# A change to a kernel

A Trainium2 kernel in raw Bass. Each change is traced through the code before it is run; then its result is given, and at the end why.

## The inputs

From the reference program:

~~~python
kernel_name = 'mk_adj_ffn_d1_adj_r2_e00a68'
~~~

The reference program's inputs, by name, type and shape:

~~~text
x: float32 [10000, 128]
adj: float32 [10000, 10000]
L0_gnn_item_feat: float32 [10000, 128]
L0_gnn_W_item: float32 [128, 128]
L0_gnn_b_item: float32 [128]
L0_gnn_W_user: float32 [128, 128]
L0_gnn_b_user: float32 [128]
L0_ffn_gate_w: float32 [128, 8]
L0_ffn_gate_b: float32 [8]
L0_ffn_w1: float32 [8, 128, 512]
L0_ffn_b1: float32 [8, 512]
L0_ffn_w2: float32 [8, 512, 128]
L0_ffn_b2: float32 [8, 128]
~~~

## The kernel

This version passes the check below. Parts that the changes do not touch are left out, as marked.

~~~python
import concourse.bass as bass
from concourse import mybir
from contextlib import ExitStack
P = 128
T = 10000
N = 10000
D = 128
E = 8
F = 512
FC = F // P
C = 1563
EPS = 1e-5
U = 500
NB = T // U
TP = 125
TJ = U // TP
PARTED = [slice(0, 112), slice(112, TP)]
KT = N // P
REST = N - KT * P
CT = 2
# ... lines 21 to 26 stand in the diff
RS = 3 * STACK
HT = 4
IT = 3
UNITS = 1 + (KT - CT) // HT
def unit_tiles(k):
    return (0, CT) if k == 0 else (CT + (k - 1) * HT, HT) if k < UNITS else (KT, 1)
def unit_of(c):
    return (c + 1) // 2 if c < FULL else UNITS
ROWS = 112
# ... lines 36 to 43 left out
SOON = 4
# ... lines 45 to 47 left out
SEQ = ([x for e in range(SOON) for x in units(e, (0, 1))] + [x for e in range(SOON) for x in units(e, (2, 3))]
# ... lines 49 to 53 left out
NS = 2
NEAR = 2 * SOON
HR = 2
# ... lines 57 to 59 left out
YT = 4
PROB, TOKEN, XN, W = 128, 129, 130, 258
NATS = 4
NOWHERE = 1 << 20
TURN = D + E
# ... lines 65 to 70 left out
def build(nc, adj_main, adj_rest, x, x_t, item_t, const, weights, w1, w2, out):
    f32, f32r, bf16, i32 = mybir.dt.float32, mybir.dt.float32r, mybir.dt.bfloat16, mybir.dt.int32
    ALU, ACT, AX = mybir.AluOpType, mybir.ActivationFunctionType, mybir.AxisListType.X
    slots = nc.dram_tensor("slots", (EMPTY + TAIL, W), f32, kind="Internal").ap()
# ... lines 75 to 77 left out
    def rows_at(first, n):
        rows = slots[bass.ds(first, n * ROWS), :] if type(first) is not int else slots[first:first + n * ROWS, :]
# ... lines 80 to 85 left out
    def program(ctx, cst, wgt):
        def pb(name):
            return ctx.enter_context(nc.psum_tensor(name, [P, 512], f32))
        def sem(name):
            return ctx.enter_context(nc.semaphore(name))
        def sb(name, shape, dt=f32):
            return ctx.enter_context(nc.sbuf_tensor(name, shape, dt))
        w1r_0 = sb("w1r0", [P, F])
        w2r_0 = sb("w2r0", [P, FC, D])
        early = sb("early", [P, max(IT * HT * P, max(GROUPS) * W)])
        itm = [early[:, i * HT * P:(i + 1) * HT * P] for i in range(IT)]
        fill = early[0:ROWS, 0:max(GROUPS) * W].rearrange("p (k w) -> p k w", w=W)
        pay = [sb(f"pay{i}", [TP, TJ, W]) for i in range(2)]
        xt = sb("xt", [P, U])
        rt = sb("rt", [P, U])
        turn = sb("turn", [P, TURN])
        ones_b = sb("ones_b", [P, P], bf16)
        warm = sb("warm", [P, 1])
        tri_b = sb("tri_b", [P, P], bf16)
        eps = sb("eps", [P, 1])
        st2 = sb("st2", [TP, TJ, 6])
# ... lines 107 to 112 stand in the diff
        esum = sb("esum", [TP, TJ])
        rsum = sb("rsum", [TP, TJ])
        prob = sb("prob", [TP, TJ, E])
        cand = sb("cand", [TP, TJ, E])
# ... lines 117 to 120 left out
        before = sb("before", [TP, TJ, E])
# ... lines 122 to 129 left out
        first = sb("first", [1, SOON])
# ... lines 131 to 133 left out
        with ExitStack() as streaming:
            def sb(name, shape, dt=f32):
                return streaming.enter_context(nc.sbuf_tensor(name, shape, dt))
            h_hi = sb("h_hi", [P, (KT + 1) * D], f32r)
            h_lo = sb("h_lo", [P, KT * D], f32r)
            raw = [sb(f"raw{i}", [P, CT * U]) for i in range(RAW)]
            a_hi = [sb(f"a_hi{i}", [P, CT * U], f32r) for i in range(SPLIT)]
            a_lo = [sb(f"a_lo{i}", [P, CT * U], f32r) for i in range(SPLIT)]
            raw_rest = sb("raw_rest", [RS, U])
            a_rest = sb("a_rest", [RS, U], f32r)
            h_sum = [sb(f"h_sum{i}", [P, HT * D]) for i in range(2)]
            xin = [sb(f"xin{i}", [TP, TJ, D]) for i in range(2)]
            st1 = sb("st1", [TP, TJ, 6])
            mv1 = sb("mv1", [TP, TJ, 2])
            std1 = sb("std1", [TP, TJ])
            rstd1 = sb("rstd1", [TP, TJ])
            xn1 = sb("xn1", [TP, TJ, D])
            xn1t = sb("xn1t", [P, U])
        GC = max(GROUPS) * ROWS
        with ExitStack() as serving:
            def sb(name, shape, dt=f32):
                return serving.enter_context(nc.sbuf_tensor(name, shape, dt))
            w1r, w2r, w1h, w1l, w2h, w2l = [w1r_0], [w2r_0], [], [], [], []
            for i in range(WR):
                if i >= 1:
                    w1r.append(sb(f"w1r{i}", [P, F]))
                    w2r.append(sb(f"w2r{i}", [P, FC, D]))
                w1h.append(sb(f"w1h{i}", [P, F], f32r))
                w1l.append(sb(f"w1l{i}", [P, F], f32r))
                w2h.append(sb(f"w2h{i}", [P, NS, D], f32r))
                w2l.append(sb(f"w2l{i}", [P, NS, D], f32r))
            yt = [sb(f"yt{i}", [P, GC]) for i in range(2)]
            nat_a = [sb(f"nat_a{i}", [ROWS, NATA, W]) for i in range(NATS)]
# ... lines 167 to 170 left out
            nat_b = [sb(f"nat_b{i}", [ROWS, BLOCKS - NATA, W]) for i in range(NATS)]
            hr = [sb(f"hr{i}", [P, FC, GC]) for i in range(HR)]
            hh = [sb(f"hh{i}", [P, NS, GC], f32r) for i in range(HR)]
            hl = [sb(f"hl{i}", [P, NS, GC], f32r) for i in range(HR)]
# ... lines 175 to 188 left out
        downs = pb("downs")
        acc = [a[:, 0:U] for a in acc]
        ps_r = [t[0:TP, 0:TJ // 2 * TURN].rearrange("p (j w) -> p j w", w=TURN) for t in turned]
        ps_l = turned[1][0:TP, 384:448]
        ps_x1 = users[:, 0:U]
# ... lines 194 to 196 left out
        ps_y = downs[:, 0:GC]
        ps_o = [t[0:ROWS, :].rearrange("p (k d) -> p k d", d=D) for t in turned]
        zeroed, empty_set, fill_set = sem("zeroed"), sem("empty_set"), sem("fill_set")
        carried, tail_ready = sem("carried"), sem("tail_ready")
        raw_full = [sem(f"raw_full{i}") for i in range(RAW)]
        rest_full = sem("rest_full")
        itm_full = [sem(f"itm_full{i}") for i in range(IT)]
        x_full = [sem(f"x_full{i}") for i in range(2)]
        hi_ready, lo_ready, chunk_done, user_added = sem("hi_ready"), sem("lo_ready"), sem("chunk_done"), sem("user_added")
        h_made, hhi_ready, hlo_ready = sem("h_made"), sem("hhi_ready"), sem("hlo_ready")
        st1_ready, mv1_ready, std1_ready, rstd1_ready = sem("st1_ready"), sem("mv1_ready"), sem("std1_ready"), sem("rstd1_ready")
        xn1_ready, xn1_turned, xn1t_ready = sem("xn1_ready"), sem("xn1_turned"), sem("xn1t_ready")
        relu_ready, x1t_ready, x1_turned, x1_ready = sem("relu_ready"), sem("x1t_ready"), sem("x1_turned"), sem("x1_ready")
# ... lines 210 to 220 stand in the diff
        nat_full = [[sem(f"nat_full{i}{g}") for g in range(G)] for i in range(NATS)]
        whi_ready, wlo_ready, x_turned = sem("whi_ready"), sem("wlo_ready"), sem("x_turned")
        xh_ready, xl_ready, up_made, relu_done = sem("xh_ready"), sem("xl_ready"), sem("up_made"), sem("relu_done")
        hh_ready, hl_ready, down_made, yt_ready = sem("hh_ready"), sem("hl_ready"), sem("down_made"), sem("yt_ready")
        y_turned, res_ready = sem("y_turned"), sem("res_ready")
        y_stored = [sem(f"y_stored{i}") for i in range(YT)]
        flagging, bad_counted = sem("flagging"), sem("bad_counted")
        written = [sem(f"written{i}") for i in range(NATS)]
        tabled, pages_early, tails_soon = sem("tabled"), sem("pages_early"), sem("tails_soon")
        TABLE_STEPS = 8
        ALL = NB * CHUNKS
        ident = cst[:, IDENT:IDENT + P]
        def blocks(e, body):
            for u in range(NB):
                body(u, u % 2)
        def order(u, c):
            return u * FULL + c
        def columns(s):
            return SEQ[s][3] * ROWS
        def finished(s):
            return [] if s == 3 else [s - 3] if s < NEAR else [s - 3, s - 2] if s == NEAR else [s - 2]
        def landed(e, g):
            return sum(16 * (GROUPS[g] // PAIR if o < SOON else 1) for o in range(e % NATS, e + 1, NATS))
        def freed(u, c, ring):
            v, b = divmod(order(u, c) - ring, FULL)
            return v * CHUNKS + b + 1
# ... lines 247 to 253 stand in the diff
                    sp.wait_ge(h_made, k - IT + 1)
                sp.dma_start(itm[k % IT][:, 0:n * P], item_t[:, at * P:(at + n) * P]).then_inc(itm_full[k % IT], 16)
            def body(u, par):
                first = type(u) is int and u == 0
                if not (type(u) is int and u < 2):
                    sp.wait_ge(xn1_ready, u - 1)
                for c in range(FULL):
                    if c == (4 if first else 0):
                        for p in PARTED:
                            sp.dma_start(xin[par][p], x_v[u, p]).then_inc(x_full[par], 16)
# ... lines 264 to 270 stand in the diff
                    n = order(u, c)
                    if n >= RAW:
                        sp.wait_ge(lo_ready, freed(u, c, RAW))
                    row, at = c * CT // PER_ROW, c * CT % PER_ROW
                    sp.dma_start(raw[n % RAW][:], adj_main[u, row, :, at * U:(at + CT) * U]).then_inc(raw_full[n % RAW], 16)
                    if c == 10:
                        if first:
                            sp.wait_ge(zeroed, 1)
                        else:
                            sp.wait_ge(lo_ready, u * CHUNKS)
# ... lines 281 to 284 left out
                    if u == NB - 1:
# ... lines 286 to 290 left out
                    if u == NB - 2 and c == 16:
# ... lines 292 to 301 left out
            def store_x1(v):
                sp.wait_ge(x1_ready, v + 1)
                for p in PARTED:
                    sp.dma_start(out_v[v, p], pay[v % 2][p, :, 0:D]).then_inc(x1_stored[v % 2], 16)
# ... lines 306 to 310 left out
            def load_w(e):
# ... lines 312 to 315 left out
                elif e >= 1:
                    sp.wait_ge(chunk_done, ALL - CHUNKS + RAW_PAST[e])
# ... lines 318 to 334 left out
            def store_y(s):
                e, _, b, k = SEQ[s]
# ... lines 337 to 343 left out
            for i in range(2):
                sp.wait_ge(scattered[i], 16 * TJ * (NB // 2 - i))
            sp.wait_ge(chunk_done, ALL - CHUNKS + NAT_PAST)
            for e in range(SOON):
                load_pairs(e, (0, 1))
            store_x1(NB - 1)
# ... lines 350 to 358 left out
            sp.wait_ge(scattered[1], 16 * TJ * NB // 2)
# ... lines 360 to 380 left out
        def _(act):
            def h_high(k):
                act.wait_ge(h_added, k + 1)
                at, n = unit_tiles(k)
                rows = P if k < UNITS else RS
                nc.scalar.activation(h_hi[0:rows, at * D:(at + n) * D], h_sum[k % 2][0:rows, 0:n * D], ACT.Copy).then_inc(hhi_ready, 1)
            def split_high(u, c):
                n = order(u, c)
# ... lines 389 to 394 stand in the diff
                if u >= 1:
                    act.wait_ge(chunk_done, u * CHUNKS)
                nc.scalar.activation(a_rest[:], raw_rest[:], ACT.Copy).then_inc(hi_ready, 1)
            def relu(v, par):
                act.wait_ge(chunk_done, (v + 1) * CHUNKS)
                if not (type(v) is int and v == 0):
                    act.wait_ge(x1_turned, v)
                nc.scalar.activation(rt[:], acc[par], ACT.Relu, bias=wgt[:, BUSER:BUSER + 1]).then_inc(relu_ready, 1)
            def std_1(u):
                act.wait_ge(mv1_ready, u + 1)
                nc.scalar.activation(std1[:], mv1[:, :, 1], ACT.Sqrt, bias=eps[0:TP, :]).then_inc(std1_ready, 1)
            def std_2(v):
                act.wait_ge(mv2_ready, v + 1)
                nc.scalar.activation(std2[:], mv2[:, :, 1], ACT.Sqrt, bias=eps[0:TP, :]).then_inc(std2_ready, 1)
            def copy_xn1t(u):
                act.wait_ge(xn1_turned, u + 1)
                if not (type(u) is int and u == 0):
                    act.wait_ge(user_added, u)
                nc.scalar.activation(xn1t[:], ps_x1, ACT.Copy).then_inc(xn1t_ready, 1)
            def copy_x1(v, par):
                act.wait_ge(x1_turned, v + 1)
                if v >= 2:
                    act.wait_ge(scattered[par], v // 2 * (16 * TJ))
                    act.wait_ge(x1_stored[par], v // 2 * 32)
# ... lines 419 to 438 stand in the diff
                    if c == (17 if u < NB - 1 else 15):
# ... lines 440 to 446 stand in the diff
                    if c == (26 if u < NB - 1 else 20) and not first:
                        exp_(u - 1)
                round_rest(u)
            def w_high(e):
# ... lines 451 to 453 left out
                if e >= WR:
                    act.wait_ge(down_made, LAST[e - WR] + 1)
                else:
# ... lines 457 to 462 stand in the diff
            blocks(act, body)
            def x_high(s):
                n = columns(s)
                act.wait_ge(x_turned, s + 1)
                if s >= XR:
                    act.wait_ge(up_made, (s - XR + 1) * FC)
                nc.scalar.activation(xh[s % XR][:, 0:n], ps_x[:, 0:n], ACT.Copy).then_inc(xh_ready, 1)
            def relu_up(s, fs=range(FC)):
                e, n = SEQ[s][0], columns(s)
                if s >= HR and fs[0] == 0:
                    act.wait_ge(down_made, s - HR + 1)
# ... lines 474 to 480 stand in the diff
                                         bias=wgt[:, o:o + 1]).then_inc(relu_done, 1)
            def y_out(s):
                e, n = SEQ[s][0], columns(s)
# ... lines 484 to 487 left out
                nc.scalar.activation(yt[s % YT][:, 0:n], ps_y[:, 0:n], ACT.Identity, bias=wgt[:, B2 + e:B2 + e + 1],
                                     accum_out=ysum[:, s:s + 1]).then_inc(yt_ready, 1)
            v = NB - 1
# ... lines 491 to 513 left out
        @block.vector
        def _(dve):
            def gate_turn():
                nc.vector.tensor_copy(turn[:, 0:D], ident)
# ... lines 518 to 527 stand in the diff
                dve.wait_ge(consts_in, 16)
                gate_turn()
                nc.vector.tensor_copy(tri_b[:], cst[:, TRI:TRI + P])
                nc.vector.tensor_copy(tok[:], cst[0:TP, TOK0:TOK0 + TJ])
            def h_add(k):
                dve.wait_ge(h_made, k + 1)
                _, n = unit_tiles(k)
                rows = P if k < UNITS else RS
                bias = wgt[0:rows, BITEM:BITEM + D].unsqueeze(1).to_broadcast([rows, n, D])
                nc.vector.tensor_tensor(h_sum[k % 2][0:rows, 0:n * D].rearrange("p (k d) -> p k d", d=D),
                                        ps_h[k % 2][0:rows, 0:n * D].rearrange("p (k d) -> p k d", d=D), bias, ALU.add).then_inc(h_added, 1)
            def h_low(k):
                dve.wait_ge(hhi_ready, k + 1)
                if k < UNITS:
                    at, n = unit_tiles(k)
                    nc.vector.tensor_tensor(h_lo[:, at * D:(at + n) * D], h_sum[k % 2][:, 0:n * D], h_hi[:, at * D:(at + n) * D].bitcast(f32),
                                            ALU.subtract).then_inc(hlo_ready, 1)
                else:
                    low = h_hi[2 * STACK:RS, KT * D:]
# ... lines 547 to 554 stand in the diff
                dve.wait_ge(hi_ready, (u + 1) * CHUNKS)
                low = a_rest[STACK:2 * STACK, :]
                nc.vector.tensor_tensor(low, raw_rest[STACK:2 * STACK, :], low.bitcast(f32), ALU.subtract).then_inc(lo_ready, 1)
            def stats_1(u, par):
                dve.wait_ge(x_full[par], (u // 2 + 1) * 32)
                for j in range(TJ):
                    last = nc.vector.bn_stats(st1[:, j, :], xin[par][:, j, :])
                last.then_inc(st1_ready, 1)
                wait_alone(dve, st1_ready, u + 1)
                for j in range(TJ):
                    last = nc.vector.bn_aggr(mv1[:, j, :], st1[:, j, :])
                last.then_inc(mv1_ready, 1)
            def norm_1(u, par):
# ... lines 568 to 573 stand in the diff
                    last = nc.vector.tensor_scalar(xn1[:, j, :], xin[par][:, j, :], mv1[:, j, 0:1], rstd1[:, j:j + 1],
                                                   ALU.subtract, ALU.mult)
                last.then_inc(xn1_ready, 1)
            def add_x1t(v):
# ... lines 578 to 580 left out
            def stats_2(v):
                dve.wait_ge(x1_ready, v + 1)
                for j in range(TJ):
                    last = nc.vector.bn_stats(st2[:, j, :], pay[v % 2][:, j, 0:D])
                last.then_inc(st2_ready, 1)
                wait_alone(dve, st2_ready, v + 1)
                for j in range(TJ):
                    last = nc.vector.bn_aggr(mv2[:, j, :], st2[:, j, :])
# ... lines 589 to 597 stand in the diff
                last.then_inc(xn2_ready, 1)
            def wide(a):
                return a.unsqueeze(2).to_broadcast([TP, TJ, E])
            steps = [0]
# ... lines 602 to 605 left out
            def gate_shift(v):
                steps[0] = 0
                gateb = wgt[0:TP, GATEB:GATEB + TJ * E].rearrange("p (j e) -> p j e", e=E)
                for i in range(2):
                    two = slice(2 * i, 2 * i + 2)
                    last = nc.vector.tensor_tensor(logit[:, two, :], ps_r[i][:, :, D:TURN],
                                                   rstd2[:, two].unsqueeze(2).to_broadcast([TP, TJ // 2, E]), ALU.mult)
                step(v, last)
                step(v, nc.vector.tensor_tensor(logit[:], logit[:], gateb, ALU.add))
                step(v, nc.vector.reduce_max(lmax[:], logit[:], AX))
                nc.vector.tensor_tensor(logit[:], logit[:], wide(lmax[:]), ALU.subtract).then_inc(shifted_ready, 1)
            def softmax(v):
# ... lines 618 to 620 left out
                step(v, nc.vector.tensor_tensor(prob[:], ex[:], wide(rsum[:]), ALU.mult))
                step(v, nc.vector.reduce_max(pay[v % 2][:, :, PROB], prob[:], AX))
            def choose(v):
                step(v, nc.vector.tensor_tensor(cand[:], prob[:], wide(pay[v % 2][:, :, PROB]), ALU.is_equal))
                step(v, nc.vector.tensor_tensor(cand[:], cand[:], cst[0:TP, REV:REV + TJ * E].rearrange("p (j e) -> p j e", e=E), ALU.mult))
                step(v, nc.vector.reduce_max(cmax[:], cand[:], AX))
            def count_rows(v):
                step(v, nc.vector.tensor_tensor(onehot[:], cand[:], wide(cmax[:]), ALU.is_equal))
                with nc.allow_low_precision(reason="counts of up to four are exact in bf16"):
# ... lines 630 to 635 left out
            def address(v):
                last = nc.vector.tensor_tensor(carry[:], carry[:], ps_l[:, 40:40 + E], ALU.add)
                if type(v) is int and v == NB - 1:
                    last.then_inc(carried, 1)
# ... lines 640 to 642 left out
                nc.vector.tensor_scalar(over[:], before[:], float(C), float(NOWHERE), ALU.is_ge, ALU.mult)
                step(v, nc.vector.tensor_tensor(where[:], before[:], cst[0:TP, EOFF:EOFF + TJ * E].rearrange("p (j e) -> p j e", e=E), ALU.add))
                step(v, nc.vector.tensor_tensor(where[:], where[:], over[:], ALU.add))
            def slots_of(v):
                nc.vector.tensor_copy(pay[v % 2][:].bitcast(i32)[:, :, TOKEN], tok[:])
                nc.vector.tensor_scalar(tok[:], tok[:], float(U), None, ALU.add)
                nc.vector.tensor_tensor(where[:], where[:], onehot[:], ALU.mult).then_inc(placed, 1)
# ... lines 650 to 662 left out
            def first_pairs():
                tstep(1, nc.vector.tensor_tensor(full[:], counts(0, SOON, PAIRS), table(PEND, SOON, PAIRS), ALU.is_ge))
                tstep(2, nc.vector.reduce_sum(first[:], full[:], AX))
                tstep(3, nc.vector.tensor_tensor(pair[:], table(TURNED, SOON, BLOCKS), first[:].unsqueeze(2).to_broadcast([1, SOON, BLOCKS]),
                                                 ALU.add))
            def wrap_pairs():
                for k in (4, 6):
                    tstep(k, nc.vector.tensor_scalar(wrap[:], pair[:], float(PAIRS), float(PAIRS), ALU.is_ge, ALU.mult))
                    tstep(k + 1, nc.vector.tensor_tensor(pair[:], pair[:], wrap[:], ALU.subtract))
            def soon_pages(blocks, ready):
                nc.vector.scalar_tensor_tensor(out=own[:, :, blocks], in0=pair[:, :, blocks], scalar=rows_of_pair,
                                               in1=table(HALF, SOON, BLOCKS)[:, :, blocks], op0=ALU.mult, op1=ALU.add)
                k = TABLE_STEPS if blocks.start == 0 else TABLE_STEPS + 1
                tstep(k, nc.vector.scalar_tensor_tensor(out=unused[:, 0:SOON, blocks], in0=pair[:, :, blocks], scalar=rows_of_pair,
                                                        in1=counts(0, SOON, blocks.stop - blocks.start), op0=ALU.mult, op1=ALU.is_ge))
                nc.vector.scalar_tensor_tensor(out=page_i[:, 0:SOON, blocks], in0=unused[:, 0:SOON, blocks], scalar=float(EMPTY),
                                               in1=own[:, :, blocks], op0=ALU.mult, op1=ALU.max).then_inc(ready, 1)
            def page_table():
                tstep(TABLE_STEPS + 3, nc.vector.tensor_tensor(unused[:, SOON:, :], table(PSTART, E, BLOCKS)[:, SOON:, :],
                                                               counts(SOON, E, BLOCKS), ALU.is_ge))
                nc.vector.scalar_tensor_tensor(out=page_i[:, SOON:, :], in0=unused[:, SOON:, :], scalar=float(EMPTY),
# ... lines 684 to 698 stand in the diff
                    elif first and c % 2 == 1 and (c + 3) // 2 <= UNITS:
                        h_add((c + 3) // 2)
                    if first and c == 9:
                        constants()
                    if c == (12 if first else 2):
                        stats_1(u, par)
                    at = STEADY if u < NB - 1 else FINAL
                    if c == at["norm_1"]:
                        norm_1(u, par)
                    if not first:
                        if c == at["add_x1t"]:
                            add_x1t(u - 1)
                        if c == at["stats_2"]:
                            stats_2(u - 1)
                        if c == at["norm_2"]:
                            rstd_2(u - 1)
                            norm_2(u - 1)
                        if c == at["gate"]:
                            gate_shift(u - 1)
                        if c == at["softmax"]:
                            softmax(u - 1)
                        if c == at["choose"]:
                            choose(u - 1)
                        if c == at["count_rows"]:
                            count_rows(u - 1)
# ... lines 724 to 728 left out
                            slots_of(u - 1)
                    if u == NB - 1:
                        if c == 27:
                            first_pairs()
# ... lines 733 to 740 stand in the diff
                dve.wait_ge(whi_ready, e + 1)
                nc.vector.tensor_tensor(w1l[i][:], w1r[i][:], w1h[i][:].bitcast(f32), ALU.subtract)
                nc.vector.tensor_tensor(w2l[i][:], w2r[i][:, 0:NS, :], w2h[i][:].bitcast(f32), ALU.subtract).then_inc(wlo_ready, 1)
            h_add(0)
            blocks(dve, body)
            def x_low(s):
                n = columns(s)
                dve.wait_ge(xh_ready, s + 1)
                nc.vector.tensor_tensor(xl[s % XR][:, 0:n], ps_x[:, 0:n], xh[s % XR][:, 0:n].bitcast(f32),
                                        ALU.subtract).then_inc(xl_ready, 1)
# ... lines 751 to 759 stand in the diff
                e, g, b, n = SEQ[s]
                dve.wait_ge(nat_full[e % NATS][g], landed(e, g))
                dve.wait_ge(y_turned, s + 1)
                rows = rows_of(e, b, n)
                for k in range(n):
                    row = rows[:, k, :]
                    last = nc.vector.scalar_tensor_tensor(out=row[:, 0:D], in0=ps_o[s % 2][:, k, :], scalar=row[:, PROB:PROB + 1],
# ... lines 767 to 779 stand in the diff
            gate_shift(v)
            norm_2(v)
            x_low(3)
            result(0)
            softmax(v)
            choose(v)
            count_rows(v)
# ... lines 787 to 790 left out
            x_low(4)
            soon_pages(slice(NATA, BLOCKS), tabled)
            page_table()
            for s in range(3, S):
                split_h(s)
                for e in range(SOON - 1, E):
                    if s == FIRST[e] - 2:
                        w_low(e)
                for t in finished(s):
                    result(t)
                if s + 2 < S:
                    x_low(s + 2)
# ... lines 803 to 805 left out
            nc.vector.tensor_scalar(yzero[:], ysum[:], 0.0, None, ALU.mult).then_inc(flagging, 1)
# ... lines 807 to 813 left out
        def _(pe):
            def make_h(k):
                if k < UNITS:
                    pe.wait_ge(itm_full[k % IT], (k // IT + 1) * 16)
                if k >= 2:
                    pe.wait_ge(h_added, k - 1)
                rows = P if k < UNITS else RS
                _, n = unit_tiles(k)
                for i in range(n):
                    items = itm[k % IT][:, i * P:(i + 1) * P] if k < UNITS else wgt[:, ITREST:ITREST + RS]
                    last = nc.tensor.matmul(ps_h[k % 2][0:rows, i * D:(i + 1) * D], items, wgt[:, WIT:WIT + D],
                                            start=(i == 0), stop=(i == n - 1))
                last.then_inc(h_made, 1)
# ... lines 827 to 838 stand in the diff
                    nc.tensor.matmul(acc[par], wh, lo, start=False, stop=False)
                    last = nc.tensor.matmul(acc[par], wl, hi, start=False, stop=False)
                last.then_inc(chunk_done, 1)
            def rest_product(u, par):
                if u == 0:
                    pe.wait_ge(hlo_ready, UNITS + 1)
                pe.wait_ge(lo_ready, (u + 1) * CHUNKS)
                nc.tensor.matmul(acc[par], h_hi[0:RS, KT * D:], a_rest[:], start=False, stop=True).then_inc(chunk_done, 1)
            def user_part(u, par):
                pe.wait_ge(xn1t_ready, u + 1)
                nc.tensor.matmul(acc[par], wgt[:, WUT:WUT + D], xn1t[:], start=False, stop=False).then_inc(user_added, 1)
            def turn_xn1(u):
                pe.wait_ge(xn1_ready, u + 1)
                for j in range(TJ):
                    last = nc.tensor.transpose(ps_x1[:, j * TP:(j + 1) * TP], xn1[:, j, :], ident[0:TP, 0:TP])
                last.then_inc(xn1_turned, 1)
            def turn_x1(v):
# ... lines 856 to 858 left out
                for j in range(TJ):
                    last = nc.tensor.matmul(ps_r[j // 2][:, j % 2, :], rt[:, j * TP:(j + 1) * TP], turn[:], start=True, stop=True)
                last.then_inc(x1_turned, 1)
            def count(v):
                pe.wait_ge(rowsum_ready, v + 1)
                nc.tensor.matmul(ps_l[:, 32:32 + E], tri_b[0:TP, 0:TP], rowsum[:], start=True, stop=True)
                nc.tensor.matmul(ps_l[:, 40:40 + E], ones_b[0:TP, 0:TP], rowsum[:], start=True, stop=True).then_inc(counts_made, 1)
            def turn_x(s):
# ... lines 867 to 870 left out
                else:
                    pe.wait_ge(xn1t_ready, NB)
                rows = rows_of(e, b, n)
                for k in range(n):
                    last = nc.tensor.transpose(ps_x[:, k * ROWS:(k + 1) * ROWS], rows[:, k, XN:W], ident[0:ROWS, 0:ROWS])
                last.then_inc(x_turned, 1)
            def body(u, par):
                first = type(u) is int and u == 0
                for c in range(FULL):
                    if first and c in (1, 2):
                        make_h(c + 1)
                    elif first and c % 2 == 1 and (c + 5) // 2 <= UNITS:
                        make_h((c + 5) // 2)
# ... lines 884 to 897 stand in the diff
                rest_product(u, par)
# ... lines 899 to 904 stand in the diff
            blocks(pe, body)
            def up(s, fs=range(FC)):
                e = SEQ[s][0]
                n, i, x = columns(s), e % WR, s % XR
                if fs[0] == 0:
                    pe.wait_ge(wlo_ready, e + 1)
                    pe.wait_ge(xl_ready, s + 1)
                for f in fs:
                    if s >= 1:
                        pe.wait_ge(relu_done, (s - 1) * FC + (f + 1))
                    elif f == FC - 1:
                        pe.wait_ge(relu_ready, NB)
                    wh, wl = w1h[i][:, f * P:(f + 1) * P], w1l[i][:, f * P:(f + 1) * P]
                    o = ps_1[f][:, 0:n]
                    nc.tensor.matmul(o, wh, xh[x][:, 0:n], start=True, stop=False)
                    nc.tensor.matmul(o, wh, xl[x][:, 0:n], start=False, stop=False)
                    nc.tensor.matmul(o, wl, xh[x][:, 0:n], start=False, stop=True).then_inc(up_made, 1)
            def down(s):
# ... lines 923 to 926 left out
                pe.wait_ge(relu_done, (s + 1) * FC)
# ... lines 928 to 931 left out
                for f in range(NS):
                    hi, lo = hh[b][:, f, 0:n], hl[b][:, f, 0:n]
# ... lines 934 to 936 left out
                for f in range(NS, FC):
                    last = nc.tensor.matmul(o, w2r[i][:, f, :], hr[b][:, f, 0:n], start=False, stop=(f == FC - 1))
                last.then_inc(down_made, 1)
            def turn_y(s):
                pe.wait_ge(yt_ready, s + 1)
                if s == 0:
                    pe.wait_ge(shifted_ready, NB)
                if s == 1:
                    pe.wait_ge(carried, 1)
                if s >= 2:
                    pe.wait_ge(res_ready, s - 1)
                for k in range(SEQ[s][3]):
                    last = nc.tensor.transpose(ps_o[s % 2][:, k, :], yt[s % YT][:, k * ROWS:(k + 1) * ROWS], ident)
                last.then_inc(y_turned, 1)
            v = NB - 1
            up(0)
            turn_x(1)
            turn_x1(v)
            up(1)
            turn_x(2)
            down(0)
            turn_x(3)
            up(2)
# ... lines 960 to 970 stand in the diff
            down(S - 1)
            turn_y(S - 2)
            turn_y(S - 1)
            pe.wait_ge(flagging, 3)
            nc.tensor.matmul(ps_x[0:1, 0:1], ybads[:], cst[:, ONES:ONES + 1], start=True, stop=True).then_inc(bad_counted, 1)
# ... lines 976 to 981 stand in the diff
                                                 pay[v % 2][:, j, :], None, bounds_check=EMPTY - 1,
                                                 oob_is_err=False).then_inc(scattered[v % 2], 16)
            pool.wait_ge(h_made, UNITS + 1)
# ... lines 985 to 987 left out
            for v in range(NB - 1):
                scatter(v)
            def write(s):
                e, _, b, n = SEQ[s]
# ... lines 992 to 998 left out
            for i in range(2):
                pool.wait_ge(x1_stored[i], 32 * NB // 2)
            write(0)
            scatter(NB - 1)
# ... lines 1003 to 1006 left out
            for i in range(2):
                pool.wait_ge(scattered[i], 16 * TJ * NB // 2)
    def guard(ctx, cst):
        def sb(name, shape, dt=f32):
            return ctx.enter_context(nc.sbuf_tensor(name, shape, dt))
        yb = sb("yb", [P, ROWS])
        row = sb("row", [ROWS, W])
# ... lines 1014 to 1020 left out
        loaded, turned, guarding, rewritten, block_free = [
            ctx.enter_context(nc.semaphore(n)) for n in ("loaded", "turned", "guarding", "rewritten", "block_free")]
# ... lines 1023 to 1031 left out
        def _(sp):
# ... lines 1033 to 1039 left out
        def _(pe):
# ... lines 1041 to 1045 left out
        def _(dve):
            def body(e, b, k):
# ... lines 1048 to 1051 left out
                step(1, nc.vector.tensor_scalar(y[:], ps[:], row[:, PROB:PROB + 1], None, ALU.mult))
                nc.vector.tensor_scalar(above[:], y[:], 0.0, 1e4, ALU.is_gt, ALU.mult)
                nc.vector.tensor_scalar(below[:], y[:], 0.0, 1e4, ALU.is_lt, ALU.mult)
                step(2, nc.vector.tensor_tensor(less[:], y[:], y[:], ALU.subtract))
                nc.vector.tensor_scalar(finite[:], less[:], 0.0, None, ALU.is_equal)
                step(3, nc.vector.tensor_tensor(fixed[:], above[:], below[:], ALU.subtract))
# ... lines 1058 to 1061 left out
        def _(pool):
# ... lines 1063 to 1070 left out
    with ExitStack() as ctx:
        not_finite = ctx.enter_context(nc.sbuf_tensor("not_finite", [1, 1], i32))
        consts_in = ctx.enter_context(nc.semaphore("consts_in"))
        wgt_in = ctx.enter_context(nc.semaphore("wgt_in"))
# ... lines 1075 to 1079 left out
        wgt = ctx.enter_context(nc.sbuf_tensor("wgt", [P, WEIGHT_W], f32))
        with ExitStack() as inner:
            program(inner, cst, wgt)
        with ExitStack() as inner:
            guard(inner, cst)
def kernel(x, adj, L0_gnn_item_feat, L0_gnn_W_item, L0_gnn_b_item, L0_gnn_W_user, L0_gnn_b_user,
# ... lines 1086 to 1097 left out
    item_t = np.ascontiguousarray(np.asarray(L0_gnn_item_feat).T)
# ... lines 1099 to 1112 left out
    weights = np.zeros((P, WEIGHT_W), f)
# ... lines 1114 to 1119 left out
    weights[:, GATEB:GATEB + TJ * E] = np.tile(np.asarray(L0_ffn_gate_b), TJ)
# ... lines 1121 to 1133 left out
~~~

## The check

Each version is built for the chip and then run in the instruction-level simulator with its race detector on. The run must end, and the outputs must be finite and agree with the reference within bounds. A version can fail by a data race, a semaphore race, a deadlock, NaN or inf, wrong values, a read of memory that it has not written, or a refusal by the build. The simulator fills memory that was never written with NaN and refuses most reads of bytes that still belong to an earlier tile.

## Change 1, to the kernel above

~~~diff
--- before.py
+++ after.py
@@ -21,6 +21,7 @@
 FULL = KT // CT
 CHUNKS = FULL + 1
 PER_ROW = 26
+WARM = 24
 RAW = 8
 SPLIT = 5
 STACK = 32
@@ -107,6 +108,8 @@
         mv2 = sb("mv2", [TP, TJ, 2])
         std2 = sb("std2", [TP, TJ])
         rstd2 = sb("rstd2", [TP, TJ])
+        shift1 = sb("shift1", [TP, TJ])
+        shift2 = sb("shift2", [TP, TJ])
         logit = sb("logit", [TP, TJ, E])
         lmax = sb("lmax", [TP, TJ])
         ex = sb("ex", [TP, TJ, E])
@@ -210,11 +213,12 @@
         gate_summed, gate_set, xt_full = sem("gate_summed"), sem("gate_set"), sem("xt_full")
         st2_ready, mv2_ready, std2_ready, rstd2_ready = sem("st2_ready"), sem("mv2_ready"), sem("std2_ready"), sem("rstd2_ready")
         xn2_ready = sem("xn2_ready")
+        shift1_ready, shift2_ready = sem("shift1_ready"), sem("shift2_ready")
         route = sem("route")
         shifted_ready, exp_ready, rowsum_ready, counts_made = sem("shifted_ready"), sem("exp_ready"), sem("rowsum_ready"), sem("counts_made")
         slots_ready, scattered = sem("slots_ready"), [sem(f"scattered{i}") for i in range(2)]
         placed, summed, set_up = sem("placed"), sem("summed"), sem("set_up")
-        h_added = sem("h_added")
+        h_added, half_ready, ones_set = sem("h_added"), sem("half_ready"), sem("ones_set")
         ROUTE_STEPS = 17
         w1_full = [sem(f"w1_full{i}") for i in range(WR)]
         w2_full = [sem(f"w2_full{i}") for i in range(WR)]
@@ -247,7 +251,6 @@
         block = ctx.enter_context(nc.Block(no_gpsimd_drain=True))
         @block.sync
         def _(sp):
-            sp.dma_start(wgt[:], weights).then_inc(wgt_in, 16)
             def load_item(k):
                 at, n = unit_tiles(k)
                 if k >= IT:
@@ -264,7 +267,7 @@
                     if first:
                         if c == 3:
                             sp.dma_start(cst[:], const).then_inc(consts_in, 16)
-                        if c <= 2:
+                        if c in (1, 2):
                             load_item(c)
                         elif c % 2 == 1 and unit_of(c) + 1 < UNITS:
                             load_item(unit_of(c) + 1)
@@ -389,6 +392,10 @@
                 act.wait_ge(raw_full[n % RAW], (n // RAW + 1) * 16)
                 if n >= SPLIT:
                     act.wait_ge(chunk_done, freed(u, c, SPLIT))
+                if n == 0:
+                    nc.scalar.activation(a_hi[0][:, 0:U], raw[0][:, 0:U], ACT.Copy).then_inc(half_ready, 1)
+                    nc.scalar.activation(a_hi[0][:, U:], raw[0][:, U:], ACT.Copy).then_inc(hi_ready, 1)
+                    return
                 nc.scalar.activation(a_hi[n % SPLIT][:], raw[n % RAW][:], ACT.Copy).then_inc(hi_ready, 1)
             def round_rest(u):
                 act.wait_ge(rest_full, (u + 1) * 48)
@@ -419,20 +426,38 @@
                 for i in range(2):
                     last = nc.scalar.activation(pay[par][:, 2 * i:2 * i + 2, 0:D], ps_r[i][:, :, 0:D], ACT.Copy)
                 last.then_inc(x1_ready, 1)
+            def norm_1(u, par):
+                act.wait_ge(shift1_ready, 1)
+                act.wait_ge(xn1_turned, u)
+                for j in range(TJ):
+                    last = nc.scalar.activation(xn1[:, j, :], xin[par][:, j, :], ACT.Identity, scale=rstd1[:, j:j + 1], bias=shift1[:, j:j + 1])
+                last.then_inc(xn1_ready, 1)
+            def norm_2(v):
+                act.wait_ge(shift2_ready, 1)
+                for j in range(TJ):
+                    last = nc.scalar.activation(pay[v % 2][:, j, XN:W], pay[v % 2][:, j, 0:D], ACT.Identity,
+                                                scale=rstd2[:, j:j + 1], bias=shift2[:, j:j + 1])
+                last.then_inc(xn2_ready, 1)
             def exp_(v):
                 act.wait_ge(shifted_ready, v + 1)
                 nc.scalar.activation(ex[:], logit[:], ACT.Exp).then_inc(exp_ready, 1)
             def body(u, par):
                 first = type(u) is int and u == 0
                 for c in range(FULL):
+                    if first and c == 0:
+                        h_high(0)
                     split_high(u, c)
-                    if first and c <= 2:
+                    if first and c in (1, 2):
                         h_high(c)
-                    elif first and c % 2 == 0:
+                    elif first and c % 2 == 0 and c > 2:
                         h_high(c // 2 + 1)
                     if c == 3 and not first:
                         relu(u - 1, 1 - par)
                     if u == NB - 1:
+                        if c == 18:
+                            norm_2(u - 1)
+                        if c == 25:
+                            norm_1(u, par)
                         for e in range(SOON - 1):
                             if c == 33 + 2 * e:
                                 w_high(e)
@@ -440,7 +465,7 @@
                         std_1(u)
                         if not first:
                             std_2(u - 1)
-                    if c == (27 if u < NB - 1 else 35):
+                    if c == (27 if u < NB - 1 else 30):
                         copy_xn1t(u)
                     if c == (13 if u < NB - 1 else 12) and not first:
                         copy_x1(u - 1, 1 - par)
@@ -457,6 +482,8 @@
                     act.wait_ge(chunk_done, ALL - CHUNKS + SPLIT_PAST[e])
                 nc.scalar.activation(w1h[i][:], w1r[i][:], ACT.Copy)
                 nc.scalar.activation(w2h[i][:], w2r[i][:, 0:NS, :], ACT.Copy).then_inc(whi_ready, 1)
+            act.dma_start(wgt[:], weights).then_inc(wgt_in, 16)
+            act.dma_start(itm[0][:, 0:CT * P], item_t[:, 0:CT * P]).then_inc(itm_full[0], 16)
             act.wait_ge(set_up, 1)
             nc.scalar.activation(warm[:], eps[:], ACT.Copy)
             act.wait_ge(wgt_in, 16)
@@ -474,7 +501,7 @@
                 for f in fs:
                     wait_alone(act, up_made, s * FC + (f + 1))
                     o = B1 + e * FC + f
-                    if f < NS:
+                    if f < NS and s >= 2:
                         nc.scalar.activation(hh[s % HR][:, f, 0:n], ps_1[f][:, 0:n], ACT.Relu,
                                              bias=wgt[:, o:o + 1]).then_inc(hh_ready, 1)
                     nc.scalar.activation(hr[s % HR][:, f, 0:n], ps_1[f][:, 0:n], ACT.Relu,
@@ -518,10 +545,10 @@
                 dve.wait_ge(gate_summed, 1)
                 nc.vector.scalar_tensor_tensor(out=turn[:, D:TURN], in0=ps_x1[:, 0:E], scalar=-1.0 / D, in1=wgt[:, GATEW:GATEW + E],
                                                op0=ALU.mult, op1=ALU.add).then_inc(gate_set, 1)
+            nc.vector.memset(ones_b[:], 1.0).then_inc(ones_set, 1)
             nc.vector.memset(raw_rest[:], 0.0).then_inc(zeroed, 1)
             nc.vector.memset(eps[:], EPS)
             nc.vector.memset(carry[:], 0.0).then_inc(set_up, 1)
-            nc.vector.memset(ones_b[:], 1.0)
             dve.wait_ge(set_up, 1)
             dve.wait_ge(wgt_in, 16)
             def constants():
@@ -547,8 +574,14 @@
                     nc.vector.tensor_tensor(low, h_sum[k % 2][2 * STACK:RS, 0:D], low.bitcast(f32),
                                             ALU.subtract).then_inc(hlo_ready, 1)
             def split_low(u, c):
+                n = order(u, c)
+                if n == 0:
+                    dve.wait_ge(half_ready, 1)
+                    nc.vector.tensor_tensor(a_lo[0][:, 0:U], raw[0][:, 0:U], a_hi[0][:, 0:U].bitcast(f32), ALU.subtract).then_inc(half_ready, 1)
+                    dve.wait_ge(hi_ready, 1)
+                    nc.vector.tensor_tensor(a_lo[0][:, U:], raw[0][:, U:], a_hi[0][:, U:].bitcast(f32), ALU.subtract).then_inc(lo_ready, 1)
+                    return
                 dve.wait_ge(hi_ready, u * CHUNKS + (c + 1))
-                n = order(u, c)
                 nc.vector.tensor_tensor(a_lo[n % SPLIT][:], raw[n % RAW][:], a_hi[n % SPLIT][:].bitcast(f32),
                                         ALU.subtract).then_inc(lo_ready, 1)
             def lower_rest(u):
@@ -568,6 +601,10 @@
                 dve.wait_ge(std1_ready, u + 1)
                 nc.vector.reciprocal(rstd1[:], std1[:]).then_inc(rstd1_ready, 1)
                 dve.wait_ge(rstd1_ready, u + 1)
+                if u == NB - 1:
+                    nc.vector.scalar_tensor_tensor(out=shift1[:], in0=mv1[:, :, 0], scalar=-1.0, in1=rstd1[:],
+                                                   op0=ALU.mult, op1=ALU.mult).then_inc(shift1_ready, 1)
+                    return
                 if u >= 1:
                     dve.wait_ge(xn1_turned, u)
                 for j in range(TJ):
@@ -589,9 +626,15 @@
                 last.then_inc(mv2_ready, 1)
             def rstd_2(v):
                 dve.wait_ge(std2_ready, v + 1)
+                if v == NB - 1:
+                    dve.wait_ge(xn2_ready, v)
                 nc.vector.reciprocal(rstd2[:], std2[:]).then_inc(rstd2_ready, 1)
                 dve.wait_ge(rstd2_ready, v + 1)
             def norm_2(v):
+                if v == NB - 2:
+                    nc.vector.scalar_tensor_tensor(out=shift2[:], in0=mv2[:, :, 0], scalar=-1.0, in1=rstd2[:],
+                                                   op0=ALU.mult, op1=ALU.mult).then_inc(shift2_ready, 1)
+                    return
                 for j in range(TJ):
                     last = nc.vector.tensor_scalar(pay[v % 2][:, j, XN:W], pay[v % 2][:, j, 0:D], mv2[:, j, 0:1], rstd2[:, j:j + 1],
                                                    ALU.subtract, ALU.mult)
@@ -684,15 +727,17 @@
                                                in1=table(PBASE, E, BLOCKS)[:, SOON:, :], op0=ALU.mult, op1=ALU.max).then_inc(pages_ready, 1)
             STEADY = dict(add_x1t=6, stats_2=15, norm_2=18, norm_1=21, gate=24, softmax=27, choose=28, count_rows=29,
                           place=35, address=36, slots=37)
-            FINAL = dict(add_x1t=6, stats_2=13, norm_2=16, norm_1=32, gate=17, softmax=20, choose=20, count_rows=21,
+            FINAL = dict(add_x1t=6, stats_2=13, norm_2=16, norm_1=22, gate=17, softmax=20, choose=20, count_rows=21,
                          place=24, address=25, slots=26)
             def body(u, par):
                 first = type(u) is int and u == 0
                 for c in range(FULL):
+                    if first and c == 0:
+                        h_low(0)
                     split_low(u, c)
-                    if first and c <= 2:
+                    if first and c in (1, 2):
                         h_low(c)
-                    elif first and c % 2 == 0:
+                    elif first and c % 2 == 0 and c > 2:
                         h_low(c // 2 + 1)
                     if first and c <= 1:
                         h_add(c + 1)
@@ -733,8 +778,6 @@
                         if c == 28:
                             wrap_pairs()
                             soon_pages(slice(0, NATA), pages_early)
-                        if c == 36:
-                            w_low(0)
                 lower_rest(u)
             def w_low(e):
                 i = e % WR
@@ -751,9 +794,11 @@
             def split_h(s):
                 n, i = columns(s), s % HR
                 dve.wait_ge(relu_done, s * FC + NS)
-                dve.wait_ge(hh_ready, (s + 1) * NS)
                 if s >= HR:
                     dve.wait_ge(down_made, s - HR + 1)
+                if s < 2:
+                    nc.vector.tensor_copy(hh[i][:, :, 0:n], hr[i][:, 0:NS, 0:n]).then_inc(hh_ready, NS)
+                dve.wait_ge(hh_ready, (s + 1) * NS)
                 nc.vector.tensor_tensor(hl[i][:, :, 0:n], hr[i][:, 0:NS, 0:n], hh[i][:, :, 0:n].bitcast(f32),
                                         ALU.subtract).then_inc(hl_ready, 1)
             def result(s):
@@ -767,13 +812,14 @@
                                                           in1=row[:, 0:D], op0=ALU.mult, op1=ALU.add)
                 last.then_inc(res_ready, 1)
             v = NB - 1
+            w_low(0)
+            x_low(0)
             w_low(1)
-            x_low(0)
-            w_low(2)
             add_x1t(v)
             split_h(0)
             x_low(1)
             stats_2(v)
+            w_low(2)
             x_low(2)
             split_h(1)
             rstd_2(v)
@@ -827,12 +873,17 @@
             def products(u, par, c):
                 if type(u) is int and u == 0:
                     pe.wait_ge(hlo_ready, unit_of(c) + 1)
-                pe.wait_ge(lo_ready, u * CHUNKS + (c + 1))
+                if u == 0 and c == 0:
+                    pe.wait_ge(half_ready, 2)
+                else:
+                    pe.wait_ge(lo_ready, u * CHUNKS + (c + 1))
                 if c == 0 and not (type(u) is int and u < 2):
                     pe.wait_ge(relu_ready, u - 1)
                 n = order(u, c) % SPLIT
                 for k in range(CT):
                     t = c * CT + k
+                    if t == 1 and u == 0:
+                        pe.wait_ge(lo_ready, 1)
                     hi, lo = a_hi[n][:, k * U:(k + 1) * U], a_lo[n][:, k * U:(k + 1) * U]
                     wh, wl = h_hi[:, t * D:(t + 1) * D], h_lo[:, t * D:(t + 1) * D]
                     nc.tensor.matmul(acc[par], wh, hi, start=(t == 0), stop=False)
@@ -884,14 +935,14 @@
                     if first and c == 8:
                         gate_sum()
                     products(u, par, c)
-                    if c == (23 if u < NB - 1 else 31):
+                    if c == (23 if u < NB - 1 else 25):
                         turn_xn1(u)
-                    if c == (30 if u < NB - 1 else 36):
+                    if c == (30 if u < NB - 1 else 30):
                         user_part(u, par)
                     if not first:
                         if c == 8:
                             turn_x1(u - 1)
-                        if c == (31 if u < NB - 1 else 20):
+                        if c == (31 if u < NB - 1 else 21):
                             count(u - 1)
                     if u == NB - 1 and c == 37:
                         turn_x(0)
@@ -899,6 +950,9 @@
             def gate_sum():
                 pe.wait_ge(consts_in, 16)
                 nc.tensor.matmul(ps_x1[:, 0:E], cst[:, ONES:ONES + P], wgt[:, GATEW:GATEW + E], start=True, stop=True).then_inc(gate_summed, 1)
+            pe.wait_ge(ones_set, 1)
+            for _ in range(WARM):
+                nc.tensor.matmul(downs[:, 0:P], ones_b[:], ones_b[:], start=True, stop=True)
             pe.wait_ge(wgt_in, 16)
             make_h(0)
             make_h(1)
@@ -960,11 +1014,14 @@
             turn_y(0)
             down(1)
             turn_x(4)
+            up(3)
             count(v)
             for s in range(3, S):
-                up(s)
-                for t in finished(s):
-                    turn_y(t)
+                if s > 3:
+                    up(s, range(0, 2))
+                    for t in finished(s):
+                        turn_y(t)
+                    up(s, range(2, FC))
                 down(s - 1)
                 if s + 2 < S:
                     turn_x(s + 2)
@@ -976,6 +1033,8 @@
         @block.gpsimd
         def _(pool):
             def scatter(v):
+                if v == NB - 2:
+                    pool.wait_ge(xn2_ready, v + 1)
                 wait_alone(pool, slots_ready, v + 1)
                 for j in range(TJ):
                     nc.gpsimd.indirect_dma_start(slots, bass.IndirectOffsetOnAxis(ap=slot_i[v % 2][:, j:j + 1], axis=0),
~~~

### Trace

1. Hunks in order:
 - `WARM = 24`.
 - `shift1` and `shift2`, [TP, TJ] f32 (16 B per partition each), and semaphores `shift1_ready`, `shift2_ready`, `half_ready`, `ones_set`.
 - The `wgt` and first `itm[0]` loads move from SP to ACT.
 - Chunk 0 is split in halves (ACT `split_high`, DVE `split_low`, PE `products`).
 - ACT gains `norm_1(19)` and `norm_2(18)`; `copy_xn1t` moves to c=30 in the last block.
 - `relu_up` writes `hh` only for s >= 2; DVE `split_h` copies it for s < 2.
 - The `ones_b` memset goes first.
 - DVE norms of the last rounds become shifts; `rstd_2(19)` gains a wait; `FINAL` norm_1 is 22.
 - `h_high(0)`/`h_low(0)` precede the chunk 0 split.
 - `w_low(0)` leaves c=36 for the tail; `w_low(2)` moves.
 - PE warm matmuls write `downs`; `turn_xn1` is at 25, `user_part` 30, `count` 21; `up(3)` precedes `count(v)`; `up` is split around `turn_y`.
 - Pool `scatter(18)` waits on `xn2_ready`.

2. Constants: KT=78, FULL=39, CHUNKS=40, UNITS=20, NB=20. The new SBUF is 32 B per partition. The total cannot be formed because lines are left out.

3. Loads. Are any items lost? ACT loads `itm[0][:, 0:256]` from columns 0:256, which is `unit_tiles(0)=(0,2)`. SP takes c=1 and 2, then c=3 gives unit 3. `load_item(3)` reuses `itm[0]` after `h_made` >= 1, and PE had waited `itm_full[0]` 16 by then. The two queues' increments are therefore ordered. `wgt_in` still gets one 16.

4. Chunk 0. ACT raises `half_ready` to 1, DVE waits 1, and its subtract raises it to 2. Could DVE's wait be met by its own increment? That increment is behind the wait, so no. PE waits 2 for t=0 and `lo_ready` 1 for t=1. Each half's reads have their writer.

5. `h_high(0)` waits `h_added` 1, given by `h_add(0)` ahead of `blocks(dve, body)`. `h_low(0)` waits `hhi_ready` 1. `products(0,0)` waits `hlo_ready` 1. `h_add(2)` overwrites `h_sum[0]` after `h_low(0)`, whose wait covers ACT's read. There is no cycle, and c=4 still gives unit 3.

6. Warm matmuls: bf16 operands into fp32 `downs`, 128 columns, each `start=True`, after `ones_set`. PE writes the bank in order; its later user `ps_y` is written by PE before ACT reads it. `pb("downs")` is its own tensor.

7. ACT `norm_2(18)`, c=18. DVE at c=16 writes `shift2` after `rstd2_ready` 19. ACT waits `shift2_ready` and writes `pay[0]` columns 130:258; its own `copy_x1(18)` had waited for the old scatter. The removed DVE increment was number 19 of `xn2_ready`; ACT now supplies it. Pool waits 19. Could DVE's `norm_2(19)` supply 19 first? `dve.wait_ge(xn2_ready, v)` with v=19 in `rstd_2` blocks that, and also guards `rstd2` from being overwritten while ACT reads it.

8. ACT `norm_1(19)`, c=25. `shift1` is written at DVE c=22, after `std1_ready` from ACT c=15. The removed DVE wait on `xn1_turned` 19 is in ACT's copy. `xin` arrival is inherited through `stats_1`. ACT increments `xn1_ready` to 20; PE `turn_xn1` waits 20 at c=25. ACT's `copy_xn1t` at c=30 and PE `user_part` at c=30 follow. `split_high(30)` needs only chunk 25 done, which precedes `turn_xn1`: no cycle. The scale and bias are [TP,1] pointers, which the Trainium skill's ScalarE activation page allows.

9. `count(18)` at c=21 waits `rowsum_ready` from DVE c=21, after `split_low(21)`, which PE already consumed. DVE's address step is at 25. Consistent.

10. PE tail. Does `up(3)` before `count(v)` lock? It needs `relu_done` up to 12 and `xl_ready` 4; `x_low(3)` precedes softmax on DVE. `NEAR = 2 * SOON` and groups (0,1) indicate two units per early expert, so s=3 is expert 1, with `w_low(1)` long done. Splitting `up(s)` around `turn_y(t)` needs `y_out(t)` ahead of the second half of `relu_up(s)`; ACT's loop is left out, so nothing is claimed there. `res_ready` for t=6 at s=8 needs `result(4)`, issued at DVE s=7: available.

11. `split_h` for s=0: waits `relu_done` 2, copies `hr[0]` to `hh[0]`, adds NS=2 to `hh_ready`, and waits 2. The shapes [P,2,n] agree, and `hh` is f32r as ACT wrote it. The added value 2 on a compute semaphore is unusual; the Trainium skill's overview says compute semaphores go by 1. No printed check refuses it.

12. `split_h(1)`: waits `relu_done` 6, copies to `hh[1]`, adds 2, waits `hh_ready` >= 4. The semaphore stood at 2. Who else adds? ACT `relu_up(2)`, f=0 and 1, adds one each. What must precede those? `down_made` >= 1, which follows `hl_ready` for s=0 only; and `up_made` 9 and 10.

13. PE `up(2)` waits `xl_ready` 3 and `relu_done` 5, then 6. On DVE, `x_low(2)` stands before `split_h(1)`. So neither `xl_ready` 3 nor `relu_done` 6 nor `down(0)` orders `up(2)` behind the copy for s=1. `turn_x(3)` also precedes `up(2)`; its waits are left out, but `ps_x` reuse points at `x_low(2)`, again before the copy. ACT's two increments can bring 2 to 4 while DVE's copy is unfinished, and the wait for 4 passes.

14. Does that wait matter? It is the only completion wait between the `tensor_copy` into `hh[1]` and the subtract reading `hh[1]`. The Trainium skill's VectorE page says a same-engine read after write needs a semaphore. Before the change ACT made every `hh_ready` increment in its own order; now two engines do.

15. Could something else order ACT? If ACT runs `exp_(19)` before `relu_up(2)`, `shifted_ready` 20 (DVE, after `split_h(1)`) would close it. That order is in left-out lines; no printed wait supplies it. For s=0, `down_made` 1 closes the same question; s=2 waits 6, and ACT's s=3 additions come after its own s=2 ones and `down_made` 2.

16. Weighing: the printed waits close the block changes. The hazard left is `hh_ready` 4, reachable by DVE's +2 or ACT's two +1. The forecast is a semaphore race there, tempered by the unseen ACT tail order.

Verdict before the run: it fails with a semaphore race (chance of passing: 45 in 100).

### Result

The version passed the check.

## Why change 1 passed

A near version deadlocked:

~~~text
DeadlockException: Deadlock detected!
simulate(): machine quiescent with 27 timeline(s) still parked — deadlock:
  core 0 I-10301: parked on SemWait { wait: SyncWait { sync_type: semaphore, id: 131, ant_name: Some("hlo_ready"), wait_mode: sem_ge_imm, wait_value: Some(2), wait_reg: None }, receive_overhead_ns: 12 }
  core 0 I-17579: parked on SemWait { wait: SyncWait { sync_type: semaphore, id: 129, ant_name: Some("h_made"), wait_mode: sem_ge_imm, wait_value: Some(21), wait_reg: None }, receive_overhead_ns: 35 }
[cut]
~~~

From that version to this one:

~~~diff
--- before.py
+++ after.py
@@ -450,5 +450,5 @@
                     if first and c in (1, 2):
                         h_high(c)
-                    elif first and c % 2 == 0:
+                    elif first and c % 2 == 0 and c > 2:
                         h_high(c // 2 + 1)
                     if c == 3 and not first:
@@ -738,5 +738,5 @@
                     if first and c in (1, 2):
                         h_low(c)
-                    elif first and c % 2 == 0:
+                    elif first and c % 2 == 0 and c > 2:
                         h_low(c // 2 + 1)
                     if first and c <= 1:
~~~

The easiest place to break was block 0, where unit 0 moved ahead of the chunk 0 split. Without a guard, `elif first and c % 2 == 0` is also true at c=0, because the branch above it now takes only 1 and 2, and it calls unit 0//2+1 = 1.

The near version did this on both engines:
- ACT's `h_high(1)` waits `h_added` 2, which DVE's `h_add(1)` gives.
- On DVE that call stands later in the same c=0 trip, behind `h_low(1)`, which waits `hhi_ready` 2.
- Only ACT's blocked `h_high(1)` could give that.

The message fits. Its `hlo_ready` 2 is PE's wait in `products` for c=1 (`unit_of(1)` = 1), and its `h_made` 21 is Pool's `pool.wait_ge(h_made, UNITS + 1)`. Both look like consequences; the ACT and DVE waits are not in the uncut part, so the pair is read from the code.

Here `c > 2` on both lines leaves only unit 0 at c=0. `h_add(1)` then runs at the end of that trip, and `h_high(1)` and `h_low(1)` come at c=1. The deciding rule, from the code, is that each engine executes its waits in program order. The simulator pass does not settle chip behaviour.

The trace in hindsight. Step 5 concluded "There is no cycle" from unit 0 and c=4, without evaluating the `elif` at c=0, the one trip where `c > 2` decides. The printed order `h_low` then `h_add(c + 1)` would have shown the risk.

The forecast went wrong from step 13 to step 16. Step 13, "the wait for 4 passes", took ACT's two `hh_ready` increments as possible before DVE's copy because the PE lines printed did not forbid it. Step 15 itself named an order that would close this: ACT's `exp_(19)`, held by `shifted_ready` 20 behind `split_h(1)`, ahead of `relu_up(2)`. Step 16 nevertheless ranked the open question as the forecast. The run reported no semaphore race; the lines of ACT's tail that would show whether that order holds are left out.

Step 10's assignment of s=3 to expert 1 is an inference from `units(e, (0, 1))`, not a count.

To carry over. When a range test such as `c <= 2` is narrowed to a list, evaluate the following `elif` for the value that dropped out, and check on each engine whether a wait it adds stands ahead of the increment the other engine needs.
